# A change to a kernel

A Trainium2 kernel in raw Bass. Each change is traced through the code before it is run; then its result is given, and at the end why.

## The inputs

From the reference program:

~~~python
kernel_name = 'mk_gnn_preln_d4_gnn_r32_5c0426'
~~~

The reference program's inputs, by name, type and shape:

~~~text
x: float32 [3125, 128]
src: int32 [100000]
dst: int32 [100000]
L0_gnn_W: float32 [128, 128]
L0_gnn_b: float32 [128]
L1_gnn_Ws: float32 [3, 128, 128]
L1_gnn_Wd: float32 [3, 128, 128]
L1_gnn_att_s: float32 [3, 4, 32]
L1_gnn_att_d: float32 [3, 4, 32]
L1_gnn_b: float32 [3, 128]
L2_gnn_M_w: float32 [128, 256]
L2_gnn_M_b: float32 [128]
L2_gnn_U_w: float32 [128, 1664]
L2_gnn_U_b: float32 [128]
L2_gnn_bn_gamma: float32 [128]
L2_gnn_bn_beta: float32 [128]
L3_gnn_W1_neigh: float32 [128, 128]
L3_gnn_W1_root: float32 [128, 128]
L3_gnn_b1: float32 [128]
L3_gnn_W2_neigh: float32 [128, 128]
L3_gnn_W2_root: float32 [128, 128]
L3_gnn_b2: float32 [128]
~~~

## The kernel

This version passes the check below. Parts that the changes do not touch are left out, as marked.

~~~python
from contextlib import ExitStack
import concourse.bass as bass
from concourse import mybir
ALU = mybir.AluOpType
ACT = mybir.ActivationFunctionType
F32 = mybir.dt.float32
BF16 = mybir.dt.bfloat16
I32 = mybir.dt.int32
P = 128
D = 128
H = 4
C = D // H
HC = C + 1
GATW = H * HC
BIG = 1.5e38
NEG_SLOPE, GAT_EPS = 0.2, 1e-16
LN_EPS, BN_EPS, STD_EPS, PNA_DELTA = 1e-5, 1e-5, 1e-30, 2.5
MEAN0, GAT, PNA, MEAN1, MEAN2 = "mean0", "gat", "pna", "mean1", "mean2"
KINDS = [MEAN0, GAT, GAT, GAT, PNA, MEAN1, MEAN2]
GAT_FIRST, PNA_PASS, OUT_PASS = 1, 4, 6
NORMED = [0, 1, 4, 5]
SLOTS = 4
ROWS_SLOTS = 2
class Pass:
    def __init__(self, number, kind, lane, before):
        self.number, self.kind = number, kind
        self.steps = 7 if kind == PNA else 14
        self.groups = lane // self.steps
        self.rounds = self.groups // SLOTS
        self.table_w = H * HC + 2 * H if kind == GAT else D
        self.step_w = {PNA: 3 * D, GAT: self.table_w}.get(kind, D)
        self.gather_at = D if kind == PNA else 0
        self.state_w = {PNA: 4 * D, GAT: GATW + H}.get(kind, D)
        self.ops = 1 if kind in (MEAN0, MEAN1, MEAN2) else 2
        self.updates = self.groups * self.steps * self.ops
        b = before
        self.gathers0 = b.gathers0 + b.rounds * b.steps * 16 if b else 0
        self.groups0 = b.groups0 + b.groups if b else 0
        self.steps0 = (b.steps0 + b.updates if b else 0) + 1
        self.rows0 = b.rows0 + b.groups // ROWS_SLOTS * 16 if b else 0
        self.small0 = b.small0 + (12 * b.groups if b.kind == GAT else 0) if b else 0
        self.exps0 = b.exps0 + (b.groups if b.kind == GAT else 0) if b else 0
    def gathered(self, rnd):
        return self.gathers0 + self.steps * 16 + rnd * (self.steps * 16)
    def updated(self, rnd, s):
        n = self.steps * self.ops
        return rnd * (SLOTS * n) + (self.steps0 + (s + 1) * n)
def build(nc, x, src, dst, W0, b0, Ws, Wd, att_s, att_d, gat_b, M_w, M_b, U_w, U_b, gamma, beta,
          W1n, W1r, b1, W2n, W2r, b2, out):
    N, E = x.shape[0], src.shape[0]
    NT = 25
    NP = N // NT
    NN = P * NT
    LANE = 784
    EP = P * LANE
    LAST_LANE = E - (P - 1) * LANE
    HI = NN // P
    assert N == NP * NT and NP <= P and 0 < LAST_LANE <= LANE and LANE % (14 * SLOTS) == 0
    passes = []
    for n, kind in enumerate(KINDS):
        passes.append(Pass(n, kind, LANE, passes[-1] if passes else None))
    GMAX = max(SLOTS * p.steps * p.step_w for p in passes)
    RMAX = max(ROWS_SLOTS * p.steps * p.state_w for p in passes)
    TW = max(p.table_w for p in passes)
    with ExitStack() as ctx:
        def sb(name, shape, dt=F32):
            return ctx.enter_context(nc.sbuf_tensor(name, shape, dt))
        def ps(name, shape):
            return ctx.enter_context(nc.psum_tensor(name, shape, F32))
        def sem(name):
            return ctx.enter_context(nc.semaphore(name))
        table_d = {w: nc.dram_tensor(f"table{w}", (NN, w), F32).ap() for w in {p.table_w for p in passes}}
        rows_d = {w: nc.dram_tensor(f"rows{w}", (EP, w), F32).ap() for w in {p.state_w for p in passes}}
        start_ad_d = nc.dram_tensor("start_ad", (EP + NN, H), F32).ap()
        degree_d = nc.dram_tensor("degree", (NN,), F32).ap()
        start_d = nc.dram_tensor("start", (NN,), F32).ap()
        last_d = nc.dram_tensor("last", (NN,), F32).ap()
        xt = sb("xt", [P, NT, D])
        hT = sb("hT", [P, NT, P])
        root = sb("root", [P, NT, D])
        ring = sb("ring", [P, GMAX + RMAX])
        side = sb("side", [P, max(LANE * H, NT * (GATW + H))])
        pick = sb("pick", [P, NN])
        src_i = sb("src_i", [P, LANE], I32)
        dst_i = sb("dst_i", [P, LANE], I32)
        lo_hi = sb("lo_hi", [P, 2, LANE])
        keep = sb("keep", [P, 2, LANE])
        fresh = sb("fresh", [P, LANE])
        src_win = sb("src_win", [P, SLOTS, 14], I32)
        keep_win = sb("keep_win", [P, SLOTS, 2, 14])
        onehot = sb("onehot", [P, 2, 14, P + HI], BF16)
        iota_lo = sb("iota_lo", [P, P])
        zeros_b = sb("zeros_b", [P, P], BF16)
        ident = sb("ident", [P, P])
        ones = sb("ones", [P, P])
        before = sb("before", [P, P])
        lane_last = sb("lane_last", [P, 2])
        node_id = sb("node_id", [P, NT])
        same = sb("same", [P, 2, P])
        dlast = sb("dlast", [P, 2, P])
        dfirst_i = sb("dfirst_i", [P, 1], I32)
        hist = sb("hist", [HI, P])
        deg = sb("deg", [P, NT])
# ... lines 104 to 106 left out
        has = sb("has", [P, NT])
# ... lines 108 to 110 left out
        amp = sb("amp", [P, NT])
# ... lines 112 to 128 left out
        lane_x = sb("lane_x", [P, 4, P])
        lane_s = sb("lane_s", [P, 4, P])
        lane_e = sb("lane_e", [P, 2, P])
        Z = sb("Z", [P, 4 * D])
        sm = sb("sm", [P, 3, NT, 2 * H])
        rden = sb("rden", [P, NT, H])
        aggT = sb("aggT", [P, 2, 4 * P])
        bn = sb("bn", [P, 3, D])
        psT = [ps(f"psT{i}", [P, 512]) for i in range(2)]
        psY = [ps(f"psY{i}", [P, 512]) for i in range(2)]
        psL = ps("psL", [P, 512])
        psZ = ps("psZ", [P, 512])
        psH = ps("psH", [P, 512])
        psS = ps("psS", [P, 512])
# ... lines 143 to 145 left out
        w_d = flat[:, 16 * D:19 * D].rearrange("p (l d) -> p l d", d=D)
        att_sb = flat[:, 19 * D:25 * D].rearrange("p (a l d) -> p a l d", l=3, d=D)
        part_i = ring[:, 0:LANE].bitcast(I32)
        def gathered_rows(p, s):
            n = p.steps * p.step_w
            return ring[:, s * n:(s + 1) * n].rearrange("p (k w) -> p k w", w=p.step_w)
        def state_rows(p, r):
            n = p.steps * p.state_w
            return ring[:, GMAX + r * n:GMAX + (r + 1) * n].rearrange("p (k w) -> p k w", w=p.state_w)
        def ytab(p):
            return ring[:, 0:NT * p.table_w].rearrange("p (t w) -> p t w", w=p.table_w)
        u = ring[:, NT * TW:NT * (TW + D)].rearrange("p (t w) -> p t w", w=D)
        bc_start = ring[:, 3400:3400 + NN]
        bc_last = ring[:, 3400 + NN:3400 + 2 * NN]
        assert 3400 + 2 * NN <= GMAX
        def ends(p):
            return ring[:, 0:NT * p.state_w].rearrange("p (t w) -> p t w", w=p.state_w)
        def pick_t(t):
            return pick[:].rearrange("q (p t) -> q t p", t=NT)[:, t, :]
        ad_lane = side[:, 0:LANE * H].rearrange("p (j h) -> p j h", h=H)
# ... lines 166 to 168 left out
        src_in, dst_in, x_in = sem("src_in"), sem("dst_in"), sem("x_in")
        w_in = sem("w_in")
        zero_in = sem("zero_in")
        const_rdy = sem("const_rdy")
# ... lines 173 to 181 left out
        y_ps, y_rdy = sem("y_ps"), sem("y_rdy")
        table_out = sem("table_out")
        ad_scattered = sem("ad_scattered")
        ad_in, ad_first_in = sem("ad_in"), sem("ad_first_in")
        gathered = [sem(f"gathered{s}") for s in range(SLOTS)]
        gate = sem("gate")
        src_rdy, keep_rdy = sem("src_rdy"), sem("keep_rdy")
        updated = sem("updated")
        small = sem("small")
        exp_in, exp_rdy = sem("exp_in"), sem("exp_rdy")
        sq_rdy = sem("sq_rdy")
        rows_out = [sem(f"rows_out{r}") for r in range(ROWS_SLOTS)]
        onehot_rdy, counted = sem("onehot_rdy"), sem("counted")
# ... lines 195 to 228 left out
        def _(sp):
# ... lines 230 to 233 left out
            sp.wait_ge(cleared, 2)
            sp.dma_start(src_i[0:P - 1, :], src[0:(P - 1) * LANE].rearrange("(p j) -> p j", j=LANE)).then_inc(src_in, 16)
            sp.dma_start(src_i[P - 1:P, 0:LAST_LANE],
                         src[(P - 1) * LANE:E].rearrange("(a j) -> a j", a=1)).then_inc(src_in, 16)
            sp.wait_ge(cleared, 3)
            sp.dma_start(xt[0:NP, :, :], x.rearrange("(p t) d -> p t d", t=NT)).then_inc(x_in, 16)
            for to, frm in loads:
                sp.dma_start(to, frm).then_inc(w_in, 16)
            sp.wait_ge(cleared, 4)
            sp.dma_start(start_ad_d[0:EP, :].rearrange("(p j) h -> p (j h)", p=P),
                         side[:, 0:LANE * H]).then_inc(zero_in, 16)
            for p in passes:
                sp.wait_ge(y_rdy, 2 * NT * (p.number + 1))
                sp.dma_start(table_d[p.table_w].rearrange("(p t) w -> p t w", t=NT), ytab(p)).then_inc(table_out, 16)
                if p.kind == GAT:
                    sp.wait_ge(ad_scattered, 16 * NT * (p.number - GAT_FIRST + 1))
                    sp.dma_start(ad_lane, start_ad_d[0:EP, :].rearrange("(p j) h -> p j h", p=P)).then_inc(ad_in, 16)
                lanes = rows_d[p.state_w].rearrange("(p j) w -> p j w", j=LANE)
                def store(rnd):
                    for s in range(SLOTS):
                        sp.wait_ge(updated, p.updated(rnd, s))
                        sp.dma_start(lanes[:, bass.ds(rnd * (SLOTS * p.steps) + s * p.steps, p.steps), :],
                                     state_rows(p, s % ROWS_SLOTS)).then_inc(rows_out[s % ROWS_SLOTS], 16)
                with sp.Fori(0, p.rounds, 1) as rnd:
                    store(rnd)
                if p.number == 0:
                    sp.wait_ge(hist_rdy, 1)
                    sp.dma_start(degree_d.rearrange("(a b) -> a b", b=P), hist[:]).then_inc(hist_out, 16)
                    sp.wait_ge(hist_out, 16)
# ... lines 263 to 266 left out
                    sp.wait_ge(seg_out, 32)
                    sp.dma_start(bc_start, start_d.partition_broadcast(P)).then_inc(seg_in, 16)
                    sp.dma_start(bc_last, last_d.partition_broadcast(P)).then_inc(seg_in, 16)
            sp.wait_ge(done, 1)
            sp.dma_start(out.rearrange("(p t) d -> p t d", t=NT), xt[0:NP, :, :]).then_inc(stored, 16)
# ... lines 272 to 277 left out
        def _(pool):
# ... lines 279 to 291 left out
            for p in passes:
                g = p.number - GAT_FIRST
                if p.kind == GAT:
# ... lines 295 to 298 left out
                    for t in range(NT):
                        pool.indirect_dma_start(out=start_ad_d, out_offset=bass.IndirectOffsetOnAxis(
                            ap=start_i[:, t:t + 1], axis=0), in_=ytab(p)[:, t, GATW + H:GATW + 2 * H],
                            in_offset=None).then_inc(ad_scattered, 16)
                pool.wait_ge(table_out, 16 * (p.number + 1))
                table = table_d[p.table_w]
                if p.kind == GAT:
                    pool.indirect_dma_start(out=ad_first[:, 0:p.table_w], out_offset=None, in_=table,
                                            in_offset=bass.IndirectOffsetOnAxis(ap=dfirst_i[:, 0:1], axis=0)
                                            ).then_inc(ad_first_in, 16)
                    pool.wait_ge(ad_scattered, 16 * NT * (g + 1))
                def gather(rnd):
                    for s in range(SLOTS):
                        pool.wait_ge(src_rdy, rnd * SLOTS + (p.groups0 + s + 1))
                        if type(rnd) is not int:
                            pool.sem_inc(gate, 1)
                        if type(rnd) is not int or rnd > 0:
                            pool.wait_ge(updated, p.updated(rnd - 1, s))
                            if type(rnd) is not int:
                                pool.sem_inc(gate, 1)
                        rows = gathered_rows(p, s)
                        for k in range(p.steps):
                            pool.indirect_dma_start(
                                out=rows[:, k, p.gather_at:p.gather_at + p.table_w], out_offset=None, in_=table,
                                in_offset=bass.IndirectOffsetOnAxis(ap=src_win[:, s, k:k + 1], axis=0)
                            ).then_inc(gathered[s], 16)
                gather(0)
                with pool.Fori(1, p.rounds, 1) as rnd:
                    gather(rnd)
                pool.wait_ge(index_rdy, 2)
                for r in range(ROWS_SLOTS):
                    pool.wait_ge(rows_out[r], p.rows0 + p.groups // ROWS_SLOTS * 16)
                pool.wait_ge(laneT_ps, p.number + 1)
                for t in range(NT):
                    pool.indirect_dma_start(out=ends(p)[:, t, :], out_offset=None, in_=rows_d[p.state_w],
# ... lines 334 to 336 left out
        def _(act):
# ... lines 338 to 340 left out
            for p in passes:
                if p.number in NORMED:
                    norm += 1
                    act.wait_ge(var_rdy, norm)
                    nc.scalar.activation(rstd[:], mv[:, :, 1], ACT.Sqrt, bias=eps[:, 0:1]).then_inc(std_rdy, 1)
                for b in range(7):
                    k = min(4, NT - 4 * b)
                    act.wait_ge(hT_ps, 7 * p.number + b + 1)
                    nc.scalar.activation(hT[:, 4 * b:4 * b + k, :],
                                         psT[b % 2][:, 0:k * P].rearrange("f (t n) -> f t n", n=P),
                                         ACT.Relu).then_inc(hT_rdy, 1)
                def window(rnd, s):
                    at = bass.ds(rnd * (SLOTS * p.steps) + s * p.steps, p.steps)
                    z = s % SLOTS
                    nc.scalar.copy(src_win[:, z, 0:p.steps], src_i[:, at]).then_inc(src_rdy, 1)
                    nc.scalar.copy(keep_win[:, z, :, 0:p.steps], keep[:, :, at]).then_inc(keep_rdy, 1)
                def group(rnd, s, final):
                    if not (final and s >= SLOTS - 2):
                        if type(rnd) is not int or rnd > 0 or s >= 2:
                            act.wait_ge(gathered[(s - 2) % SLOTS], p.gathered(rnd if s >= 2 else rnd - 1))
                            act.wait_ge(updated, p.updated(rnd, s - 2))
                        window(rnd, s + 2)
                    if p.kind == GAT:
                        act.wait_ge(small, rnd * (12 * SLOTS) + (p.small0 + 12 * s + 9))
                        nc.scalar.activation(cw_b[:], d_b[:], ACT.Exp).then_inc(exp_rdy, 1)
                    if p.kind == PNA:
                        rows = gathered_rows(p, s)
                        act.wait_ge(gathered[s], p.gathered(rnd))
                        nc.scalar.activation(rows[:, :, 0:D], rows[:, :, D:2 * D], ACT.Square).then_inc(sq_rdy, 1)
                        nc.scalar.mul(rows[:, :, 2 * D:3 * D], rows[:, :, D:2 * D], -1.0).then_inc(sq_rdy, 1)
                if p.number:
                    act.wait_ge(updated, p.steps0 - 1)
                window(0, 0)
                window(0, 1)
                for s in range(SLOTS):
                    group(0, s, False)
                with act.Fori(1, p.rounds - 1, 1) as rnd:
                    for s in range(SLOTS):
# ... lines 379 to 381 left out
                if p.number == 0:
                    act.wait_ge(ln_in, 1)
                    nc.scalar.activation(amp[:], deg[:], ACT.Ln, bias=1.0).then_inc(ln_rdy, 1)
                if p.kind == GAT:
                    g = p.number - GAT_FIRST
# ... lines 387 to 402 left out
        def _(pe):
            pe.wait_ge(const_rdy, 5)
            pe.wait_ge(w_in, 16 * len(loads))
            for b in range(4):
                if b >= 2:
                    pe.wait_ge(wT_rdy, b - 1)
                for k in range(4):
                    ins = nc.tensor.transpose(psT[b % 2][:, k * P:(k + 1) * P], w_raw[:, 4 * b + k, :], ident[:])
                ins.then_inc(wT_ps, 1)
            pe.wait_ge(dl_rdy, 1)
            nc.tensor.transpose(psL[:, 0:P], dlast[:, 0, :], ident[:]).then_inc(dl_ps, 1)
            pe.wait_ge(wT_rdy, 4)
            for p in passes:
                g = p.number - GAT_FIRST
                pe.wait_ge(u_rdy, p.number + 1)
                for b in range(7):
                    if b >= 2:
                        pe.wait_ge(hT_rdy, 7 * p.number + b - 1)
                    for t in range(4 * b, min(4 * b + 4, NT)):
                        ins = nc.tensor.transpose(psT[b % 2][:, (t % 4) * P:(t % 4 + 1) * P], u[:, t, :], ident[:])
# ... lines 423 to 425 left out
                for t in range(NT):
                    pe.wait_ge(hT_rdy, 7 * p.number + t // 4 + 1)
                    if t >= 2:
                        pe.wait_ge(y_rdy, 2 * NT * p.number + 2 * (t - 1))
                    nc.tensor.matmul(psY[t % 2][:, 0:w.shape[1]], hT[:, t, :], w, start=True, stop=True).then_inc(y_ps, 1)
                if p.number == 0:
                    pe.wait_ge(cleared, 5)
                    nc.tensor.matmul(psH[0:HI, 0:P], zeros_b[:, 0:HI], zeros_b[:], start=True, stop=False,
                                     skip_group_check=True)
                    def count(rnd):
                        for s in range(SLOTS):
                            pe.wait_ge(onehot_rdy, rnd * (2 * SLOTS) + 2 * (s + 1))
                            for k in range(p.steps):
                                ins = nc.tensor.matmul(psH[0:HI, 0:P], onehot[:, s % 2, k, P:P + HI],
                                                       onehot[:, s % 2, k, 0:P], start=False, stop=False,
                                                       skip_group_check=True)
                            ins.then_inc(counted, 1)
                    with pe.Fori(0, p.rounds, 1) as rnd:
                        count(rnd)
                    nc.tensor.matmul(psH[0:HI, 0:P], zeros_b[:, 0:HI], zeros_b[:], start=False, stop=True,
                                     skip_group_check=True).then_inc(counted, 1)
                    pe.wait_ge(sums_rdy, 1)
                    nc.tensor.matmul(psS[:, 0:1], before[:], tmp[:, 0, NT - 1:NT], start=True, stop=True).then_inc(base_ps, 1)
                    pe.wait_ge(pick_rdy, 1)
                    for t in range(NT):
                        ins = nc.tensor.matmul(psS[:, 32 + t:33 + t], pick_t(t), ones[:, 0:1], start=True, stop=True)
                    ins.then_inc(cross_ps, 1)
                parts = {GAT: 3, PNA: 4}.get(p.kind, 1)
                if p.kind == GAT:
                    pe.wait_ge(laneL_rdy, 3 * (g + 1))
                else:
                    pe.wait_ge(updated, p.updated(p.rounds - 1, SLOTS - 1))
# ... lines 458 to 503 left out
        def _(dve):
            v = nc.vector
            chain = [0]
            def link(ins):
                chain[0] += 1
                ins.then_inc(dve_chain, 1)
                dve.wait_ge(dve_chain, chain[0])
            def over_heads(a, n):
                return a.unsqueeze(len(a.shape)).broadcast_to(list(a.shape) + [n])
            def over_feats(a):
                return a.unsqueeze(2).broadcast_to([P, NT, D])
            def over_tiles(a):
                return a.unsqueeze(1).broadcast_to([P, NT, D])
# ... lines 517 to 548 left out
                for n in range(3):
                    link(v.reduce_sum(w_att[:, n, D + H * k:D + H * (k + 1)],
                                      att_sb[:, k, n, :].rearrange("p (h c) -> p h c", h=H), mybir.AxisListType.X))
            dve.wait_ge(x_in, 16)
            norm = 0
            for p in passes:
                g = p.number - GAT_FIRST
                if p.number in NORMED:
# ... lines 557 to 569 left out
                y = ytab(p)
                if p.kind == GAT:
                    link(v.memset(y[:, :, C:GATW:HC], 1.0))
                for t in range(NT):
                    dve.wait_ge(y_ps, NT * p.number + t + 1)
                    pt = psY[t % 2]
                    if p.kind == GAT:
                        v.tensor_copy(y[:, t, 0:GATW].rearrange("p (h c) -> p h c", h=H)[:, :, 0:C],
                                      pt[:, 0:D].rearrange("p (h c) -> p h c", h=H)).then_inc(y_rdy, 1)
                        v.tensor_copy(y[:, t, GATW:GATW + 2 * H], pt[:, D:D + 2 * H]).then_inc(y_rdy, 1)
                    elif p.kind == MEAN0:
                        v.tensor_copy(y[:, t, :], pt[:, 0:D]).then_inc(y_rdy, 1)
                        v.tensor_copy(root[:, t, :], pt[:, 0:D]).then_inc(y_rdy, 1)
                    else:
                        bias = {PNA: BM, MEAN1: B1, MEAN2: B2}[p.kind]
                        v.tensor_copy(y[:, t, :], pt[:, 0:D]).then_inc(y_rdy, 1)
                        v.tensor_tensor(root[:, t, :], pt[:, D:2 * D], rowb[:, bias, :], ALU.add).then_inc(y_rdy, 1)
                if p.kind == GAT:
                    dve.wait_ge(ad_in, 16 * (g + 1))
                    link(v.tensor_tensor(ad_lane, ad_lane, over_heads(fresh[:], H), ALU.mult))
                    dve.wait_ge(ad_first_in, 16 * (g + 1))
# ... lines 591 to 595 left out
                if p.number:
                    for r in range(ROWS_SLOTS):
                        dve.wait_ge(rows_out[r], p.rows0)
                dve.wait_ge(table_out, 16 * (p.number + 1))
                v.memset(state_rows(p, 1)[:, p.steps - 1, :], 0.0).then_inc(updated, 1)
                def group(rnd, s):
                    rows, r = gathered_rows(p, s), s % ROWS_SLOTS
                    state = state_rows(p, r)
                    prev = [state_rows(p, 1 - r)[:, p.steps - 1, :]] + [state[:, k, :] for k in range(p.steps - 1)]
                    n0 = p.steps0 + s * p.steps * p.ops
                    at = rnd * (SLOTS * p.steps * p.ops)
                    if p.number == 0:
                        if type(rnd) is not int or rnd > 0 or s >= 2:
                            dve.wait_ge(counted, rnd * SLOTS + (s - 1))
                        for c, (a, n) in enumerate(((0, P), (P, HI))):
                            digit = lo_hi[:, c, bass.ds(rnd * (SLOTS * p.steps) + s * p.steps, p.steps)]
# ... lines 612 to 621 left out
                        def after(n):
                            dve.wait_ge(small, sat + (s0 + n))
# ... lines 624 to 653 left out
                    elif p.kind == PNA:
                        dve.wait_ge(sq_rdy, rnd * (2 * SLOTS) + 2 * (s + 1))
                        for k in range(p.steps):
                            dve.wait_ge(updated, at + (n0 + 2 * k - (1 if s or k or type(rnd) is not int or rnd else 0)))
                            v.scalar_tensor_tensor(state[:, k, 0:2 * D], prev[k][:, 0:2 * D], kw[:, 0, k:k + 1],
                                                   rows[:, k, 0:2 * D], ALU.mult, ALU.add).then_inc(updated, 1)
                            dve.wait_ge(updated, at + (n0 + 2 * k))
                            v.scalar_tensor_tensor(state[:, k, 2 * D:4 * D], prev[k][:, 2 * D:4 * D], kw[:, 1, k:k + 1],
                                                   rows[:, k, D:3 * D], ALU.min, ALU.max).then_inc(updated, 1)
                    else:
                        for k in range(p.steps):
                            dve.wait_ge(updated, at + (n0 + k))
                            v.scalar_tensor_tensor(state[:, k, :], prev[k], kw[:, 0, k:k + 1], rows[:, k, :],
                                                   ALU.mult, ALU.add).then_inc(updated, 1)
                for s in range(SLOTS):
                    group(0, s)
                with dve.Fori(1, p.rounds, 1) as rnd:
                    for s in range(SLOTS):
                        group(rnd, s)
                dve.wait_ge(updated, p.updated(p.rounds - 1, SLOTS - 1))
                if p.number == 0:
                    dve.wait_ge(counted, p.groups + 1)
                    v.tensor_copy(hist[:], psH[0:HI, 0:P]).then_inc(hist_rdy, 1)
                    dve.wait_ge(deg_in, 16)
                    v.tensor_copy(tmp[:, 3, :], deg[:]).then_inc(ln_in, 1)
# ... lines 679 to 681 left out
                    link(v.tensor_scalar(last[:], tmp[:, 0, :], psS[:, 0:1], None, ALU.add))
                    v.tensor_tensor(start[:], last[:], deg[:], ALU.subtract).then_inc(seg_rdy, 1)
                    dve.wait_ge(seg_rdy, 1)
                    v.tensor_scalar(last[:], last[:], -1.0, None, ALU.add).then_inc(seg_rdy, 1)
# ... lines 686 to 696 left out
                    link(v.reciprocal(tmp[:, 2, :], tmp[:, 2, :]))
                    link(v.tensor_tensor(hrec[:], tmp[:, 2, :], has[:], ALU.mult))
                    dve.wait_ge(ln_rdy, 1)
                    link(v.tensor_scalar(att[:], amp[:], 1e-30, None, ALU.add))
                    link(v.reciprocal(att[:], att[:]))
                    link(v.tensor_scalar(att[:], att[:], PNA_DELTA, None, ALU.mult))
                    link(v.tensor_scalar(amp[:], amp[:], 1.0 / PNA_DELTA, None, ALU.mult))
                    dve.wait_ge(seg_in, 32)
                    link(v.tensor_scalar(pick[:], bc_start, lane_last[:, 0:1], None, ALU.is_le))
                    link(v.scalar_tensor_tensor(pick[:], bc_last, lane_last[:, 0:1], pick[:], ALU.is_gt, ALU.mult))
                    v.scalar_tensor_tensor(pick[:], bc_last, lane_last[:, 1:2], pick[:], ALU.is_le, ALU.mult).then_inc(pick_rdy, 1)
                    dve.wait_ge(cross_ps, 1)
                    link(v.tensor_scalar(cbias[:], psS[:, 32:32 + NT], -1.0, BIG, ALU.add, ALU.mult))
# ... lines 710 to 829 left out
_INS = ["x", "src", "dst", "L0_gnn_W", "L0_gnn_b", "L1_gnn_Ws", "L1_gnn_Wd", "L1_gnn_att_s", "L1_gnn_att_d", "L1_gnn_b",
        "L2_gnn_M_w", "L2_gnn_M_b", "L2_gnn_U_w", "L2_gnn_U_b", "L2_gnn_bn_gamma", "L2_gnn_bn_beta",
        "L3_gnn_W1_neigh", "L3_gnn_W1_root", "L3_gnn_b1", "L3_gnn_W2_neigh", "L3_gnn_W2_root", "L3_gnn_b2"]
def kernel(**inputs):
# ... lines 834 to 839 left out
    for name in _INS:
        a = _np.ascontiguousarray(inputs[name])
        arrays[f"in_{name}_dram"] = a
        args.append(nc.dram_tensor(f"in_{name}_dram", a.shape, _mybir.dt.from_np(a.dtype), kind="ExternalInput").ap())
    x = inputs["x"]
    args.append(nc.dram_tensor("out_0_dram", tuple(x.shape), _mybir.dt.float32, kind="ExternalOutput").ap())
# ... lines 846 to 849 left out
~~~

## The check

Each version is built for the chip and then run in the instruction-level simulator with its race detector on. The run must end, and the outputs must be finite and agree with the reference within bounds. A version can fail by a data race, a semaphore race, a deadlock, NaN or inf, wrong values, a read of memory that it has not written, or a refusal by the build. The simulator fills memory that was never written with NaN and refuses most reads of bytes that still belong to an earlier tile.

## Change 1, to the kernel above

~~~diff
--- before.py
+++ after.py
@@ -5,6 +5,7 @@
 ACT = mybir.ActivationFunctionType
 F32 = mybir.dt.float32
 BF16 = mybir.dt.bfloat16
+F16 = mybir.dt.float16
 I32 = mybir.dt.int32
 P = 128
 D = 128
@@ -25,6 +26,8 @@
     def __init__(self, number, kind, lane, before):
         self.number, self.kind = number, kind
         self.steps = 7 if kind == PNA else 14
+        self.by_pe = self.steps // 7
+        self.by_dma = self.steps - self.by_pe
         self.groups = lane // self.steps
         self.rounds = self.groups // SLOTS
         self.table_w = H * HC + 2 * H if kind == GAT else D
@@ -34,14 +37,15 @@
         self.ops = 1 if kind in (MEAN0, MEAN1, MEAN2) else 2
         self.updates = self.groups * self.steps * self.ops
         b = before
-        self.gathers0 = b.gathers0 + b.rounds * b.steps * 16 if b else 0
+        self.gathers0 = b.gathers0 + b.rounds * b.by_dma * 16 if b else 0
         self.groups0 = b.groups0 + b.groups if b else 0
         self.steps0 = (b.steps0 + b.updates if b else 0) + 1
         self.rows0 = b.rows0 + b.groups // ROWS_SLOTS * 16 if b else 0
+        self.src_bc0 = b.src_bc0 + b.groups // 2 * 16 if b else 0
         self.small0 = b.small0 + (12 * b.groups if b.kind == GAT else 0) if b else 0
         self.exps0 = b.exps0 + (b.groups if b.kind == GAT else 0) if b else 0
     def gathered(self, rnd):
-        return self.gathers0 + self.steps * 16 + rnd * (self.steps * 16)
+        return self.gathers0 + self.by_dma * 16 + rnd * (self.by_dma * 16)
     def updated(self, rnd, s):
         n = self.steps * self.ops
         return rnd * (SLOTS * n) + (self.steps0 + (s + 1) * n)
@@ -51,6 +55,7 @@
     NT = 25
     NP = N // NT
     NN = P * NT
+    MID = N // 2
     LANE = 784
     EP = P * LANE
     LAST_LANE = E - (P - 1) * LANE
@@ -72,6 +77,7 @@
         table_d = {w: nc.dram_tensor(f"table{w}", (NN, w), F32).ap() for w in {p.table_w for p in passes}}
         rows_d = {w: nc.dram_tensor(f"rows{w}", (EP, w), F32).ap() for w in {p.state_w for p in passes}}
         start_ad_d = nc.dram_tensor("start_ad", (EP + NN, H), F32).ap()
+        pe_src_d = nc.dram_tensor("pe_src_d", (2, 2 * LANE // 14 * P), F16).ap()
         degree_d = nc.dram_tensor("degree", (NN,), F32).ap()
         start_d = nc.dram_tensor("start", (NN,), F32).ap()
         last_d = nc.dram_tensor("last", (NN,), F32).ap()
@@ -83,12 +89,10 @@
         pick = sb("pick", [P, NN])
         src_i = sb("src_i", [P, LANE], I32)
         dst_i = sb("dst_i", [P, LANE], I32)
-        lo_hi = sb("lo_hi", [P, 2, LANE])
         keep = sb("keep", [P, 2, LANE])
         fresh = sb("fresh", [P, LANE])
         src_win = sb("src_win", [P, SLOTS, 14], I32)
         keep_win = sb("keep_win", [P, SLOTS, 2, 14])
-        onehot = sb("onehot", [P, 2, 14, P + HI], BF16)
         iota_lo = sb("iota_lo", [P, P])
         zeros_b = sb("zeros_b", [P, P], BF16)
         ident = sb("ident", [P, P])
@@ -97,7 +101,6 @@
         lane_last = sb("lane_last", [P, 2])
         node_id = sb("node_id", [P, NT])
         same = sb("same", [P, 2, P])
-        dlast = sb("dlast", [P, 2, P])
         dfirst_i = sb("dfirst_i", [P, 1], I32)
         hist = sb("hist", [HI, P])
         deg = sb("deg", [P, NT])
@@ -132,8 +135,10 @@
         Z = sb("Z", [P, 4 * D])
         sm = sb("sm", [P, 3, NT, 2 * H])
         rden = sb("rden", [P, NT, H])
-        aggT = sb("aggT", [P, 2, 4 * P])
         bn = sb("bn", [P, 3, D])
+        table_s = sb("table_s", [P, NT, 3, TW], BF16)
+        src_bc = sb("src_bc", [P, 2, 2 * P], F16)
+        node_c = sb("node_c", [P, NT])
         psT = [ps(f"psT{i}", [P, 512]) for i in range(2)]
         psY = [ps(f"psY{i}", [P, 512]) for i in range(2)]
         psL = ps("psL", [P, 512])
@@ -146,6 +151,13 @@
         w_d = flat[:, 16 * D:19 * D].rearrange("p (l d) -> p l d", d=D)
         att_sb = flat[:, 19 * D:25 * D].rearrange("p (a l d) -> p a l d", l=3, d=D)
         part_i = ring[:, 0:LANE].bitcast(I32)
+        lo_hi = pick[:, 0:2 * LANE].rearrange("p (a j) -> p a j", a=2)
+        onehot = side[:].bitcast(BF16)[:, 0:2 * 14 * (P + HI)].rearrange("p (a k w) -> p a k w", a=2, k=14)
+        dlast = lane_s[:, 0:2, :]
+        pe_src = Z[0:2 * LANE // 14, 0:P].bitcast(F16).rearrange("k (v p) -> k v p", p=P)
+        def is_src_of(p):
+            at = side[:, 0:NT * P] if p.kind == PNA else hT[:].rearrange("f t n -> f (t n)")
+            return at.bitcast(BF16).rearrange("p (t e) -> p t e", t=NT)
         def gathered_rows(p, s):
             n = p.steps * p.step_w
             return ring[:, s * n:(s + 1) * n].rearrange("p (k w) -> p k w", w=p.step_w)
@@ -158,6 +170,9 @@
         bc_start = ring[:, 3400:3400 + NN]
         bc_last = ring[:, 3400 + NN:3400 + 2 * NN]
         assert 3400 + 2 * NN <= GMAX
+        aggT = ring[:, NT * 4 * D:NT * 4 * D + 8 * P].rearrange("p (a w) -> p a w", a=2)
+        rest = ring[:, NT * (TW + D):NT * (2 * TW + D)].rearrange("p (t w) -> p t w", w=TW)
+        assert NT * (2 * TW + D) <= GMAX and NT * 4 * D + 8 * P <= GMAX + RMAX
         def ends(p):
             return ring[:, 0:NT * p.state_w].rearrange("p (t w) -> p t w", w=p.state_w)
         def pick_t(t):
@@ -185,6 +200,12 @@
         ad_in, ad_first_in = sem("ad_in"), sem("ad_first_in")
         gathered = [sem(f"gathered{s}") for s in range(SLOTS)]
         gate = sem("gate")
+        pe_src_ps, pe_src_rdy, pe_src_out = sem("pe_src_ps"), sem("pe_src_rdy"), sem("pe_src_out")
+        pe_cols = sem("pe_cols")
+        src_bc_in = [sem(f"src_bc_in{z}") for z in range(2)]
+        is_src_rdy = sem("is_src_rdy")
+        fetched, fetched_rdy = sem("fetched"), sem("fetched_rdy")
+        hi_rdy, rest_rdy, mid_rdy, split_rdy = sem("hi_rdy"), sem("rest_rdy"), sem("mid_rdy"), sem("split_rdy")
         src_rdy, keep_rdy = sem("src_rdy"), sem("keep_rdy")
         updated = sem("updated")
         small = sem("small")
@@ -242,6 +263,9 @@
             sp.wait_ge(cleared, 4)
             sp.dma_start(start_ad_d[0:EP, :].rearrange("(p j) h -> p (j h)", p=P),
                          side[:, 0:LANE * H]).then_inc(zero_in, 16)
+            sp.wait_ge(pe_src_rdy, 2)
+            sp.dma_start(pe_src_d.rearrange("v (k p) -> k v p", p=P), pe_src).then_inc(pe_src_out, 16)
+            sp.wait_ge(pe_src_out, 16)
             for p in passes:
                 sp.wait_ge(y_rdy, 2 * NT * (p.number + 1))
                 sp.dma_start(table_d[p.table_w].rearrange("(p t) w -> p t w", t=NT), ytab(p)).then_inc(table_out, 16)
@@ -249,13 +273,25 @@
                     sp.wait_ge(ad_scattered, 16 * NT * (p.number - GAT_FIRST + 1))
                     sp.dma_start(ad_lane, start_ad_d[0:EP, :].rearrange("(p j) h -> p j h", p=P)).then_inc(ad_in, 16)
                 lanes = rows_d[p.state_w].rearrange("(p j) w -> p j w", j=LANE)
-                def store(rnd):
+                def broadcast(rnd, s):
+                    n = p.by_pe * P
+                    sp.dma_start(src_bc[:, s % 2, 0:n], pe_src_d[1 if p.kind == PNA else 0, bass.ds(
+                        rnd * (SLOTS * n) + s * n, n)].partition_broadcast(P)).then_inc(src_bc_in[s % 2], 16)
+                if p.number:
+                    sp.wait_ge(is_src_rdy, NT * p.groups0)
+                broadcast(0, 0)
+                broadcast(0, 1)
+                def store(rnd, final=False):
                     for s in range(SLOTS):
+                        if not (final and s >= SLOTS - 2):
+                            sp.wait_ge(is_src_rdy, rnd * (NT * SLOTS) + NT * (p.groups0 + s + 1))
+                            broadcast(rnd, s + 2)
                         sp.wait_ge(updated, p.updated(rnd, s))
                         sp.dma_start(lanes[:, bass.ds(rnd * (SLOTS * p.steps) + s * p.steps, p.steps), :],
                                      state_rows(p, s % ROWS_SLOTS)).then_inc(rows_out[s % ROWS_SLOTS], 16)
-                with sp.Fori(0, p.rounds, 1) as rnd:
+                with sp.Fori(0, p.rounds - 1, 1) as rnd:
                     store(rnd)
+                store(p.rounds - 1, final=True)
                 if p.number == 0:
                     sp.wait_ge(hist_rdy, 1)
                     sp.dma_start(degree_d.rearrange("(a b) -> a b", b=P), hist[:]).then_inc(hist_out, 16)
@@ -307,6 +343,7 @@
                                             in_offset=bass.IndirectOffsetOnAxis(ap=dfirst_i[:, 0:1], axis=0)
                                             ).then_inc(ad_first_in, 16)
                     pool.wait_ge(ad_scattered, 16 * NT * (g + 1))
+                pool.wait_ge(split_rdy, 5 * (p.number + 1))
                 def gather(rnd):
                     for s in range(SLOTS):
                         pool.wait_ge(src_rdy, rnd * SLOTS + (p.groups0 + s + 1))
@@ -317,7 +354,7 @@
                             if type(rnd) is not int:
                                 pool.sem_inc(gate, 1)
                         rows = gathered_rows(p, s)
-                        for k in range(p.steps):
+                        for k in range(p.by_dma):
                             pool.indirect_dma_start(
                                 out=rows[:, k, p.gather_at:p.gather_at + p.table_w], out_offset=None, in_=table,
                                 in_offset=bass.IndirectOffsetOnAxis(ap=src_win[:, s, k:k + 1], axis=0)
@@ -349,11 +386,31 @@
                     nc.scalar.activation(hT[:, 4 * b:4 * b + k, :],
                                          psT[b % 2][:, 0:k * P].rearrange("f (t n) -> f t n", n=P),
                                          ACT.Relu).then_inc(hT_rdy, 1)
+                for b in range(6):
+                    w = p.table_w
+                    if b < 5:
+                        act.wait_ge(y_rdy, 2 * NT * p.number + 10 * (b + 1))
+                        nc.scalar.copy(table_s[:, 5 * b:5 * b + 5, 0, 0:w], ytab(p)[:, 5 * b:5 * b + 5, :]).then_inc(hi_rdy, 1)
+                    if b >= 1:
+                        act.wait_ge(rest_rdy, 5 * p.number + b)
+                        nc.scalar.copy(table_s[:, 5 * b - 5:5 * b, 1, 0:w], rest[:, 5 * b - 5:5 * b, 0:w]).then_inc(mid_rdy, 1)
                 def window(rnd, s):
                     at = bass.ds(rnd * (SLOTS * p.steps) + s * p.steps, p.steps)
                     z = s % SLOTS
                     nc.scalar.copy(src_win[:, z, 0:p.steps], src_i[:, at]).then_inc(src_rdy, 1)
                     nc.scalar.copy(keep_win[:, z, :, 0:p.steps], keep[:, :, at]).then_inc(keep_rdy, 1)
+                def fetch(rnd, s, final=False):
+                    if final and s == SLOTS:
+                        return
+                    act.wait_ge(fetched, rnd * SLOTS + (p.groups0 + s + 1))
+                    z = s % SLOTS
+                    if type(rnd) is not int or rnd > 0 or s >= SLOTS:
+                        act.wait_ge(updated, p.updated(rnd - 1, s))
+                    rows = gathered_rows(p, z)
+                    for k in range(p.by_pe):
+                        ins = nc.scalar.copy(rows[:, p.by_dma + k, p.gather_at:p.gather_at + p.table_w],
+                                             psY[k][:, 0:p.table_w])
+                    ins.then_inc(fetched_rdy, 1)
                 def group(rnd, s, final):
                     if not (final and s >= SLOTS - 2):
                         if type(rnd) is not int or rnd > 0 or s >= 2:
@@ -363,15 +420,23 @@
                     if p.kind == GAT:
                         act.wait_ge(small, rnd * (12 * SLOTS) + (p.small0 + 12 * s + 9))
                         nc.scalar.activation(cw_b[:], d_b[:], ACT.Exp).then_inc(exp_rdy, 1)
-                    if p.kind == PNA:
+                        fetch(rnd, s + 1, final)
+                    elif p.kind == PNA:
                         rows = gathered_rows(p, s)
                         act.wait_ge(gathered[s], p.gathered(rnd))
+                        act.wait_ge(fetched_rdy, rnd * SLOTS + (p.groups0 + s + 1))
                         nc.scalar.activation(rows[:, :, 0:D], rows[:, :, D:2 * D], ACT.Square).then_inc(sq_rdy, 1)
                         nc.scalar.mul(rows[:, :, 2 * D:3 * D], rows[:, :, D:2 * D], -1.0).then_inc(sq_rdy, 1)
+                        fetch(rnd, s + 1, final)
+                    else:
+                        fetch(rnd, s + 1, final)
                 if p.number:
                     act.wait_ge(updated, p.steps0 - 1)
                 window(0, 0)
                 window(0, 1)
+                act.wait_ge(split_rdy, 5 * (p.number + 1))
+                act.wait_ge(table_out, 16 * (p.number + 1))
+                fetch(0, 0)
                 for s in range(SLOTS):
                     group(0, s, False)
                 with act.Fori(1, p.rounds - 1, 1) as rnd:
@@ -411,6 +476,10 @@
                 ins.then_inc(wT_ps, 1)
             pe.wait_ge(dl_rdy, 1)
             nc.tensor.transpose(psL[:, 0:P], dlast[:, 0, :], ident[:]).then_inc(dl_ps, 1)
+            for c in range(2):
+                pe.wait_ge(pe_cols, c + 1)
+                nc.tensor.transpose(psS[0:2 * LANE // 14, c * P:(c + 1) * P], lane_x[:, c, 0:2 * LANE // 14],
+                                    ident[:]).then_inc(pe_src_ps, 1)
             pe.wait_ge(wT_rdy, 4)
             for p in passes:
                 g = p.number - GAT_FIRST
@@ -428,20 +497,39 @@
                     if t >= 2:
                         pe.wait_ge(y_rdy, 2 * NT * p.number + 2 * (t - 1))
                     nc.tensor.matmul(psY[t % 2][:, 0:w.shape[1]], hT[:, t, :], w, start=True, stop=True).then_inc(y_ps, 1)
+                def fetch(rnd):
+                    for s in range(SLOTS):
+                        for k in range(p.by_pe):
+                            if type(rnd) is not int or rnd > 0 or s > 0:
+                                if k == 0:
+                                    pe.wait_ge(fetched_rdy, rnd * SLOTS + (p.groups0 + s))
+                            for t in range(NT):
+                                if k == 0:
+                                    pe.wait_ge(is_src_rdy, rnd * (NT * SLOTS) + (NT * (p.groups0 + s) + t + 1))
+                                for c in range(3):
+                                    ins = nc.tensor.matmul(psY[k][:, 0:p.table_w], is_src_of(p)[:, t, k * P:(k + 1) * P],
+                                                           table_s[:, t, c, 0:p.table_w],
+                                                           start=(t == 0 and c == 0), stop=(t == NT - 1 and c == 2))
+                        ins.then_inc(fetched, 1)
+                        if p.number == 0:
+                            count(rnd, s)
+                pe.wait_ge(y_rdy, 2 * NT * (p.number + 1))
+                pe.wait_ge(split_rdy, 5 * (p.number + 1))
                 if p.number == 0:
                     pe.wait_ge(cleared, 5)
                     nc.tensor.matmul(psH[0:HI, 0:P], zeros_b[:, 0:HI], zeros_b[:], start=True, stop=False,
                                      skip_group_check=True)
-                    def count(rnd):
-                        for s in range(SLOTS):
-                            pe.wait_ge(onehot_rdy, rnd * (2 * SLOTS) + 2 * (s + 1))
-                            for k in range(p.steps):
-                                ins = nc.tensor.matmul(psH[0:HI, 0:P], onehot[:, s % 2, k, P:P + HI],
-                                                       onehot[:, s % 2, k, 0:P], start=False, stop=False,
-                                                       skip_group_check=True)
-                            ins.then_inc(counted, 1)
-                    with pe.Fori(0, p.rounds, 1) as rnd:
-                        count(rnd)
+                    def count(rnd, s):
+                        pe.wait_ge(onehot_rdy, rnd * (2 * SLOTS) + 2 * (s + 1))
+                        for k in range(p.steps):
+                            ins = nc.tensor.matmul(psH[0:HI, 0:P], onehot[:, s % 2, k, P:P + HI],
+                                                   onehot[:, s % 2, k, 0:P], start=False, stop=False,
+                                                   skip_group_check=True)
+                        ins.then_inc(counted, 1)
+                fetch(0)
+                with pe.Fori(1, p.rounds, 1) as rnd:
+                    fetch(rnd)
+                if p.number == 0:
                     nc.tensor.matmul(psH[0:HI, 0:P], zeros_b[:, 0:HI], zeros_b[:], start=False, stop=True,
                                      skip_group_check=True).then_inc(counted, 1)
                     pe.wait_ge(sums_rdy, 1)
@@ -549,7 +637,19 @@
                 for n in range(3):
                     link(v.reduce_sum(w_att[:, n, D + H * k:D + H * (k + 1)],
                                       att_sb[:, k, n, :].rearrange("p (h c) -> p h c", h=H), mybir.AxisListType.X))
+            dve.wait_ge(src_in, 32)
+            dve.wait_ge(const_rdy, 5)
+            link(v.tensor_scalar(node_c[:], node_id[:], -float(MID), None, ALU.add))
+            for c, n in enumerate((14, 7)):
+                m = n // 7
+                cols = src_i[:].rearrange("p (g n) -> p g n", n=n)[:, :, n - m:n]
+                v.tensor_scalar(lane_x[:, c, 0:2 * LANE // 14].rearrange("p (g m) -> p g m", m=m), cols,
+                                -float(MID), None, ALU.add).then_inc(pe_cols, 1)
+            for c in range(2):
+                dve.wait_ge(pe_src_ps, 2)
+                v.tensor_copy(pe_src[:, c, :], psS[0:2 * LANE // 14, c * P:(c + 1) * P]).then_inc(pe_src_rdy, 1)
             dve.wait_ge(x_in, 16)
+            dve.wait_ge(zero_in, 16)
             norm = 0
             for p in passes:
                 g = p.number - GAT_FIRST
@@ -570,6 +670,18 @@
                 y = ytab(p)
                 if p.kind == GAT:
                     link(v.memset(y[:, :, C:GATW:HC], 1.0))
+                w = p.table_w
+                def split(b):
+                    if 1 <= b <= 5:
+                        at = slice(5 * b - 5, 5 * b)
+                        dve.wait_ge(hi_rdy, 5 * p.number + b)
+                        dve.wait_ge(y_rdy, 2 * NT * p.number + 10 * b)
+                        v.tensor_tensor(rest[:, at, 0:w], y[:, at, :], table_s[:, at, 0, 0:w], ALU.subtract).then_inc(rest_rdy, 1)
+                    if b >= 2:
+                        at = slice(5 * b - 10, 5 * b - 5)
+                        dve.wait_ge(mid_rdy, 5 * p.number + b - 1)
+                        v.tensor_tensor(table_s[:, at, 2, 0:w], rest[:, at, 0:w], table_s[:, at, 1, 0:w],
+                                        ALU.subtract).then_inc(split_rdy, 1)
                 for t in range(NT):
                     dve.wait_ge(y_ps, NT * p.number + t + 1)
                     pt = psY[t % 2]
@@ -584,6 +696,10 @@
                         bias = {PNA: BM, MEAN1: B1, MEAN2: B2}[p.kind]
                         v.tensor_copy(y[:, t, :], pt[:, 0:D]).then_inc(y_rdy, 1)
                         v.tensor_tensor(root[:, t, :], pt[:, D:2 * D], rowb[:, bias, :], ALU.add).then_inc(y_rdy, 1)
+                    if t % 5 == 4:
+                        split(t // 5)
+                split(5)
+                split(6)
                 if p.kind == GAT:
                     dve.wait_ge(ad_in, 16 * (g + 1))
                     link(v.tensor_tensor(ad_lane, ad_lane, over_heads(fresh[:], H), ALU.mult))
@@ -598,8 +714,20 @@
                         dve.wait_ge(rows_out[r], p.rows0)
                 dve.wait_ge(table_out, 16 * (p.number + 1))
                 v.memset(state_rows(p, 1)[:, p.steps - 1, :], 0.0).then_inc(updated, 1)
-                def group(rnd, s):
+                def one_hots(rnd, s):
+                    n = p.by_pe * P
+                    if type(rnd) is not int or rnd > 0 or s > 0:
+                        dve.wait_ge(fetched, rnd * SLOTS + (p.groups0 + s))
+                    dve.wait_ge(src_bc_in[s % 2], rnd * 32 + (p.src_bc0 + s // 2 * 16 + 16))
+                    for t in range(NT):
+                        v.tensor_scalar(is_src_of(p)[:, t, 0:n], src_bc[:, s % 2, 0:n], node_c[:, t:t + 1], None,
+                                        ALU.is_equal).then_inc(is_src_rdy, 1)
+                one_hots(0, 0)
+                def group(rnd, s, final=False):
                     rows, r = gathered_rows(p, s), s % ROWS_SLOTS
+                    if not (final and s == SLOTS - 1):
+                        one_hots(rnd, s + 1)
+                    dve.wait_ge(fetched_rdy, rnd * SLOTS + (p.groups0 + s + 1))
                     state = state_rows(p, r)
                     prev = [state_rows(p, 1 - r)[:, p.steps - 1, :]] + [state[:, k, :] for k in range(p.steps - 1)]
                     n0 = p.steps0 + s * p.steps * p.ops
@@ -667,9 +795,11 @@
                                                    ALU.mult, ALU.add).then_inc(updated, 1)
                 for s in range(SLOTS):
                     group(0, s)
-                with dve.Fori(1, p.rounds, 1) as rnd:
+                with dve.Fori(1, p.rounds - 1, 1) as rnd:
                     for s in range(SLOTS):
                         group(rnd, s)
+                for s in range(SLOTS):
+                    group(p.rounds - 1, s, final=True)
                 dve.wait_ge(updated, p.updated(p.rounds - 1, SLOTS - 1))
                 if p.number == 0:
                     dve.wait_ge(counted, p.groups + 1)
@@ -697,6 +827,7 @@
                     link(v.reciprocal(tmp[:, 2, :], tmp[:, 2, :]))
                     link(v.tensor_tensor(hrec[:], tmp[:, 2, :], has[:], ALU.mult))
                     dve.wait_ge(ln_rdy, 1)
+                    link(v.tensor_tensor(amp[:], amp[:], has[:], ALU.mult))
                     link(v.tensor_scalar(att[:], amp[:], 1e-30, None, ALU.add))
                     link(v.reciprocal(att[:], att[:]))
                     link(v.tensor_scalar(att[:], att[:], PNA_DELTA, None, ALU.mult))
~~~

### Trace

1. The hunks, in order.
   - Pass fields: `by_pe` 2 (1 for PNA), `by_dma` 12 (6); the `gathered` arithmetic; `src_bc0`.
   - DRAM `pe_src_d` (2, 14336) F16.
   - `lo_hi`, `onehot`, `dlast` and `aggT` become views of `pick`, `side`, `lane_s` and `ring`.
   - New `table_s`, `src_bc`, `node_c`, and the views `pe_src`, `is_src_of`, `rest`.
   - New semaphores.
   - SP: index store, broadcasts, peeled last round.
   - Pool: `split_rdy` wait, fewer gathers.
   - ACT: hi and mid copies, `fetch`.
   - PE: two transposes to `psS`, one-hot matmuls into `psY`, `count` interleaved.
   - DVE: index columns, `split`, `one_hots`, peeled round, `amp*has`.

2. Sizes. GMAX = 4·7·384 = 10752, RMAX = 2·7·512 = 7168, so ring is 17920. TW = 140.
   - `rest` is 6700..10200, below 10752.
   - `aggT` is 12800..13824, and PNA `ends` stops at 12800.
   - `lo_hi` needs 1568 of 3200; `onehot` needs 4284 bf16 of 6800; `is_src_of` takes 6400 bf16 from either 3200-float source.
   - Added: 21000+1024+100 bytes. Removed: 6272+8568+1024+4096. Net growth is 2164 bytes per partition. The printed tiles come to roughly 190 KB in decimal units; the omitted ones prevent a total.

3. Index columns. For c=0, `cols` is columns 12:14 of 56 groups, giving lane_x column 2g+j. For c=1 it is column 6 of 112 groups. Both give 112. The transposes fill psS[0:112, 0:256] in one bank; DVE waits `pe_src_ps` 2 before either read, so there is no bank conflict. Does the second transpose's start flag hurt the first? The Trainium skill's PSUM page says bits are cleared, not data, and nothing accumulates. Indices minus MID stay below 2048 in magnitude, exact in F16.
   The flat position is (2g+j)·128+p, which agrees with `rnd*(SLOTS*n)+s*n`, n=256. PNA gives g·128+p. SP waits `pe_src_out` before broadcasting.

4. Startup cycle? PE waits `pe_cols` after wT and dl transposes are issued and before `wT_rdy` 4. DVE reaches `pe_cols` after its weight work, needing only earlier PE outputs, SP's input loads (`src_in` among them) and `const_rdy`. DVE then waits `zero_in`, issued by SP before its `pe_src_rdy` wait. No cycle in the printed lines. That `zero_in` wait also protects `side` before `onehot` overwrites it.

5. Table split. ACT copies hi(0) at `y_rdy` 10, hi(1) at 20, then mid(0) at `rest_rdy` 1. DVE does `split(1)` after t=9, where y_rdy is 20: hi_rdy 1 is reachable. `split(2)` after t=14 needs mid_rdy 1, whose producer needs y_rdy 20 and rest_rdy 1, both done. `split(5)` does the fifth rest and fourth low part; `split(6)` needs mid_rdy 5. ACT at b=5 supplies it. split_rdy totals 5 per pass. Three bf16 parts carry 24 significant bits, so the one-hot product restores the row closely.

6. Broadcasts. one_hots 0, 2, 4 on slot 0 wait base+16, 32, 48; round 1, s=0 waits 32+16 = 48, the same event. SP sends s+2 only after `is_src_rdy` reaches NT·(groups0+s+1), meaning DVE finished reading that slot. Middle trip rnd=12, s=3 sends group 53; last trip rnd=13 sends 54 and 55, then skips. Each slot has one DMA in flight. The next pass first waits `is_src_rdy` at NT·groups0. Counts are unambiguous.

7. One-hot buffer. `one_hots(rnd,s+1)` waits `fetched` = groups0+4rnd+s+1, so PE has finished group s. The first of a pass writes hT only after DVE saw all 25 `y_ps`. PNA uses side, leaving hT intact for any later use. GAT keeps side for `ad_lane` and uses hT. Omitted PE lines could read hT late in other passes, but MEAN roots are formed in `root`.

8. PE and ACT on psY. Before group s PE waits `fetched_rdy` groups0+s, so both banks were read. `fetched` rides the last matmul of k=1; matmuls complete in program order by the TensorE page. First use waits for all `y_rdy`. Each k has its own start and stop, 75 matmuls, 140 fp32 columns at most: one bank.

9. Do ACT row writes collide with earlier ring readers? Slot 0 rows 12 and 13 in GAT are ring 1680..1960, which ytab scatter DMAs read. ACT has no `ad_scattered` wait of its own. But SP loads `ad_lane` only after all scatters, DVE waits `ad_in` before `one_hots(0,0)`, PE waits `is_src_rdy`, and ACT waits `fetched`. That chain orders it. `table_out` and `split_rdy` cover the other readers.
   For s=4, `updated(rnd-1,4)` equals group (rnd,0), the prior owner of slot 0. For rnd=0 it is steps0+n. Correct.

10. Steady cycle, pass 0. DVE group s: one_hots(s+1) needs fetched(s); then fetched_rdy(s) from ACT; then onehots. PE: fetch(s), count(s), fetch(s+1). fetch(s) does not need count(s), and count(s) needs DVE, which needs ACT's copy of s and the earlier count of s-2. ACT group s fetches s+1 after any `small` wait; that `small` comes from DVE group s, which of ACT's fetches needs only fetched_rdy(s). PNA likewise: Square(s) follows fetched_rdy(s), then fetch(s+1). Last group: ACT returns at s=SLOTS and DVE skips, so counts end at 56 or 112.

11. Gathers: 12·16 = 192 per round per slot, and `gathered` uses the same number. Pool waits split_rdy before overwriting `rest`. ACT's self-wait precedes the Square over all seven rows.

12. Aliases over time. `lo_hi` is last read in pass 0 rounds; `pick` is written after them. `onehot` is last read by PE before `counted` is final; `ad_lane` arrives in pass 1. `aggT` is formed after `ends`, which follows `rows_out` and `laneT_ps`; the next state memset is after the next y phase. Setup uses of `pick` and `lane_s` are partly left out.

13. Can unused partitions poison the sum through 0·NaN? xt is cleared before loading. `amp*has` gives 0, att becomes at most 2.5e30, and a std near 1e-15 keeps products near 1e15, finite.

14. Nothing printed fails. The riskiest access is ACT's copy into ring rows 12 and 13 during the GAT scatters, closed by `dve.wait_ge(ad_in, 16 * (g + 1))` ahead of `one_hots(0, 0)`. Residual risk is in the omitted setup and tail lines around the aliases and in SBUF space. The forecast is a pass.

Verdict before the run: it passes the check (chance of passing: 75 in 100).

### Result

The version passed the check.

## Why change 1 passed

A near version failed with a data race:

~~~text
RaceCondition: Single-core race (core 0)
READ(ring) without proper synchronization with prior op WRITE(ring) which is Activation instruction #1164, but this READ is only synchronized with Activation instructions through #1160.
Prior Instruction I-4829 : ACT TensorCopy wait:S[fetched]>=225 out=[dt.float32@ring_set+2432:[[17920, 128], [1, 128]]] in=[dt.float32@psY0_set:[[512, 128], [1, 128]]]  update:S[fetched_rdy]++1
Current Instruction I-4833 : ACT Activation wait:S[gathered0]>=10848 out=[dt.float32@ring_set:[[17920, 128], [384, 7], [1, 128]]] in=[dt.float32@ring_set+128:[[17920, 128], [384, 7], [1, 128]], 0, 1, 0] func=ActivationFunctionType.Square  update:S[sq_rdy]++1
~~~

From that version to this one:

~~~diff
--- before.py
+++ after.py
@@ -425,4 +425,5 @@
                         rows = gathered_rows(p, s)
                         act.wait_ge(gathered[s], p.gathered(rnd))
+                        act.wait_ge(fetched_rdy, rnd * SLOTS + (p.groups0 + s + 1))
                         nc.scalar.activation(rows[:, :, 0:D], rows[:, :, D:2 * D], ACT.Square).then_inc(sq_rdy, 1)
                         nc.scalar.mul(rows[:, :, 2 * D:3 * D], rows[:, :, D:2 * D], -1.0).then_inc(sq_rdy, 1)
~~~

The easiest place to break is ACT reading back, in the PNA pass, a row that ACT itself has just written. `fetch(0, 0)` copies `psY[0]` into row 6 of slot 0. That row starts at 6·384 = 2304, and the copy lands at `ring` + 2432. `ACT.Square` then reads seven rows from offset 128, and the last of them starts at 2432 too.

The wait on `gathered[s]` covers only the six rows that Pool gathers. Its value, 10752 + 6·16 = 10848, counts nothing from ACT. The missing line is `act.wait_ge(fetched_rdy, rnd * SLOTS + (p.groups0 + s + 1))`: at group 0 it waits for 225, which the copy's own `.then_inc(fetched_rdy, 1)` supplies. It also covers the `mul` that follows.

The near version lacked exactly this line. Its message names the pair: I-4829, the copy waiting on `fetched` >= 225, and I-4833, the Square waiting on `gathered0` >= 10848, synchronized with ACT only through #1160 while the write is #1164. The deciding rule, which the message bears out for this pair: off TensorE, issue order of two compute instructions on one engine does not order a read after a write, so a completion wait or an explicit drain is needed. The Trainium skill's VectorE page agrees in kind, with a measured stale read of a ScalarE accumulator output used as the next op's `scale`. This pair on a chip is not run.

The trace in hindsight. Step 11 decided it: "ACT's self-wait precedes the Square over all seven rows". It is brief and omits the row arithmetic (row 6 at 2432, wait value 225), but it names the right line. Step 14 ranked another access, the GAT copy into rows 12 and 13, as riskiest; its closing chain through `ad_in` holds.



Steps 7 and 12 met left-out lines for late `hT` reads and the setup use of `pick` and `lane_s`, step 13 rested on unseen clearing of `xt`, and step 2 could not total the space. The pass settles these for the build and the simulator on the check's inputs, and nothing about the chip.

To carry over. When part of a buffer filled by DMA is now written by the same engine that later reads the whole of it, check that the reader waits on that engine's own write semaphore as well as on the DMA's.
